# A change to a kernel

A Trainium2 kernel in raw Bass. Each change is traced through the code before it is run; then its result is given, and at the end why.

## The inputs

From the reference program:

~~~python
kernel_name = 'mk_hybrid_d2_jaxref_r8_19b6b9'
~~~

The reference program's inputs, by name, type and shape:

~~~text
L0_attn_a_hidden_states: float32 [4, 512, 256]
L0_attn_a_in_proj_w: float32 [1024, 256]
L0_attn_a_conv_w: float32 [512, 4]
L0_attn_a_conv_b: float32 [512]
L0_attn_a_x_proj_w: float32 [48, 512]
L0_attn_a_dt_proj_w: float32 [512, 16]
L0_attn_a_dt_proj_b: float32 [512]
L0_attn_a_A_log: float32 [512, 16]
L0_attn_a_D: float32 [512]
L0_attn_a_out_proj_w: float32 [256, 512]
L0_attn_b_w_atten: float32 [768, 256]
L0_attn_b_w_proj: float32 [256, 256]
L0_ffn_gate_w: float32 [32, 256]
L0_ffn_gate_b: float32 [32]
L0_ffn_w_gate: float32 [32, 256, 128]
L0_ffn_b_gate: float32 [32, 128]
L0_ffn_w_up: float32 [32, 256, 128]
L0_ffn_b_up: float32 [32, 128]
L0_ffn_w_down: float32 [32, 128, 256]
L0_ffn_b_down: float32 [32, 256]
L1_attn_a_W_qkv: float32 [256, 3072]
L1_attn_a_W_out: float32 [2048, 256]
L1_attn_a_s: float32 [1, 8, 4]
L1_attn_b_W_lat: float32 [256, 128]
L1_attn_b_b_lat: float32 [128]
L1_attn_b_W_d: float32 [256, 2048]
L1_attn_b_b_d: float32 [2048]
L1_attn_b_W_proj: float32 [2048, 256]
L1_attn_b_b_proj: float32 [256]
L1_ffn_gate_weight: float32 [128, 256]
L1_ffn_gate_up_proj: float32 [48, 192, 256]
L1_ffn_down_proj: float32 [48, 256, 96]
L1_ffn_old_to_new: int32 [128]
~~~

## The kernel

This version passes the check below. Parts that the changes do not touch are left out, as marked.

~~~python
from contextlib import ExitStack
import numpy as np
import concourse.bass as bass
from concourse import mybir
from concourse.alu_op_type import AluOpType as ALU
F32 = mybir.dt.float32
BF16 = mybir.dt.bfloat16
I32 = mybir.dt.int32
U32 = mybir.dt.uint32
ACT = mybir.ActivationFunctionType
AX = mybir.AxisListType.X
P = 128
BATCH, SEQ, D_MODEL = 4, 512, 256
TOKENS = BATCH * SEQ
TILES = TOKENS // P
TPB = SEQ // P
KC = D_MODEL // P
# ... lines 18 to 20 left out
BLK = D_INNER // P
# ... lines 22 to 26 left out
class Counter:
    def __init__(self, ctx, nc, name, base=0):
        self.sem = ctx.enter_context(nc.semaphore(name))
        self.base = base
    def at(self, n):
# ... lines 32 to 38 stand in the diff
class Steps:
    def __init__(self, eng, counter):
        self.eng, self.counter, self.n, self.loop = eng, counter, 0, 0
    def then(self, instruction):
        self.n += 1
        instruction.then_inc(self.counter.sem, 1)
        self.eng.wait_ge(self.counter.sem, self.counter.at(self.loop + self.n))
class Core:
    pass
def setup(nc, ctx, t):
    c = Core()
    c.nc, c.t, c.ctx = nc, t, ctx
    c.counters = {n: Counter(ctx, nc, n, 1) for n in FROM_ONE}
    c.x = ctx.enter_context(nc.sbuf_tensor("residual", [P, TILES * D_MODEL], F32))
    c.ident = ctx.enter_context(nc.sbuf_tensor("ident", [P, P], F32))
    c.banks = [ctx.enter_context(nc.psum_tensor(f"bank{i}", [P, 512], F32)) for i in range(8)]
    c.zeros = ctx.enter_context(nc.sbuf_tensor("zeros", [P, 512], BF16))
    c.ones = ctx.enter_context(nc.sbuf_tensor("ones", [P, P], BF16))
    return c
def counter(c, name):
    if name not in c.counters:
        c.counters[name] = Counter(c.ctx, c.nc, name)
    return c.counters[name]
def load_residual(c):
    nc = c.nc
    FILL = 8192
    loaded, made, filled = counter(c, "x_loaded"), counter(c, "const_made"), counter(c, "filled")
# ... lines 66 to 95 left out
def store_residual(c):
    nc = c.nc
    stored = counter(c, "x_stored")
# ... lines 99 to 104 left out
def layer_norm(c, xnT, xn=None, loads=None):
# ... lines 106 to 108 left out
    with ExitStack() as s:
        sb = lambda name, shape: s.enter_context(nc.sbuf_tensor(name, shape, F32, allow_name_mangling=True))
# ... lines 111 to 118 left out
        with nc.Block() as block:
# ... lines 120 to 156 left out
            def _(pe):
                for i in range(TILES):
# ... lines 159 to 161 left out
                    src = normal(i, i % 2)
                    for k in range(KC):
                        last = pe.transpose(c.banks[i % 2][:, k * P:(k + 1) * P],
# ... lines 165 to 171 left out
def mamba(c):
    nc, t = c.nc, c.t
    with ExitStack() as s:
        sb = lambda name, shape, dt=F32: s.enter_context(nc.sbuf_tensor(name, shape, dt))
# ... lines 176 to 183 left out
        loaded = counter(c, "mb_loaded")
# ... lines 185 to 187 left out
        LOADS = [
# ... lines 189 to 205 left out
        with ExitStack() as q:
            xp = q.enter_context(nc.sbuf_tensor("mb_xpad", [P, 2 * WP], F32))
            cv = q.enter_context(nc.sbuf_tensor("mb_cv", [P, 2 * SEQ], F32))
            with nc.Block() as block:
                @block.tensor
                def _(pe):
                    for eb in range(2 * BLK):
                        with pe.Fori(0, BATCH // 2) as j:
                            for u in range(2):
# ... lines 215 to 219 left out
                                for k in range(KC):
                                    last = pe.matmul(c.banks[u][:, :],
# ... lines 222 to 250 left out
                def _(dve):
# ... lines 252 to 254 left out
                    for b in range(BLK):
                        with dve.Fori(0, BATCH // 2) as j:
                            for u in range(2):
# ... lines 258 to 260 left out
                                dst = cv[:, u * SEQ:(u + 1) * SEQ]
# ... lines 262 to 287 left out
        xdbl, xkept, stored = counter(c, "mb_xdbl"), counter(c, "mb_xkept"), counter(c, "mb_bc_stored")
        dtp, dtr = counter(c, "mb_dtp"), counter(c, "mb_dtr")
        soft, summed = counter(c, "mb_soft"), counter(c, "mb_summed")
        with ExitStack() as q:
            dbl = q.enter_context(nc.sbuf_tensor("mb_dbl", [48, TOKENS], F32))
            with nc.Block() as block:
                @block.tensor
                def _(pe):
                    for b in range(BATCH):
                        if b >= 2:
                            pe.wait_ge(xkept.sem, xkept.at(b - 1))
                        for k in range(BLK):
                            last = pe.matmul(c.banks[b % 2][0:48, :], w_x[:, k * 48:(k + 1) * 48],
# ... lines 301 to 356 left out
        with nc.Block() as block:
            @block.tensor
            def _(pe):
                for i in range(TILES):
                    if i >= 2:
                        pe.wait_ge(added.sem, added.at(i - 1))
                    for k in range(BLK):
                        last = pe.matmul(c.banks[i % 2][:, 0:D_MODEL],
# ... lines 365 to 377 left out
def mamba_scan(c, xact, zgate, dt, ux, a_coef, dskip, bcT):
# ... lines 379 to 385 left out
    with ExitStack() as s:
        sb = lambda name, shape, dt=F32: s.enter_context(nc.sbuf_tensor(name, shape, dt))
# ... lines 388 to 395 left out
        for half in range(2):
            lo = half * HALF
            with nc.Block() as block:
# ... lines 399 to 411 left out
                def _(act):
                    with act.Fori(0, D_STATE // 2) as j:
                        for v in range(2 * BLK):
                            n, b = divmod(v, BLK)
                            step = j * (2 * BLK) + v
# ... lines 417 to 428 left out
                def _(pool):
                    with pool.Fori(0, D_STATE // 2) as j:
                        for v in range(2 * BLK):
                            n, b = divmod(v, BLK)
                            step = j * (2 * BLK) + v
# ... lines 434 to 444 left out
                def _(dve):
# ... lines 446 to 449 left out
                    with dve.Fori(0, D_STATE // 2) as j:
                        for v in range(2 * BLK):
                            n, b = divmod(v, BLK)
                            step = j * (2 * BLK) + v
# ... lines 454 to 480 left out
                def _(pe):
                    for k in range(8):
                        pe.matmul(c.banks[k][:, :], c.zeros[:, 0:P], c.zeros[:, :], start=True, stop=False)
                    with pe.Fori(0, D_STATE // 2) as j:
                        for v in range(2 * BLK):
                            b = v % BLK
                            pe.wait_ge(used.sem, used.at(j * (2 * BLK) + v + 1))
                            for q in range(2):
                                last = pe.matmul(c.banks[2 * b + q][:, :], c.ident[:, :],
                                                 H[v % 4][:, q * SEQ:(q + 1) * SEQ], start=False, stop=False)
                            last.then_inc(out.sem, 1)
                    for k in range(8):
                        last = pe.matmul(c.banks[k][:, :], c.zeros[:, 0:P], c.zeros[:, :], start=False, stop=True)
                    last.then_inc(summed.sem, 1)
# ... lines 495 to 498 left out
def moe(c, which):
    nc, t = c.nc, c.t
    if which == 0:
        E, K, I, ROWS, NT, cap = M0_E, M0_K, M0_I, P, M0_TILES, None
    else:
        E, K, I, ROWS, NT, cap = M1_E, M1_K, M1_I, M1_CAP, M1_E, M1_CAP
    xs, ys = t[f"scratch_xs{which}"], t[f"scratch_ys{which}"]
    GU = 2 * I
    TK = TILES * K
    EB = -(-E * TILES // 512)
    TPBANK = TILES // EB
    with ExitStack() as s:
        sb = lambda name, shape, dt=F32: s.enter_context(nc.sbuf_tensor(name, shape, dt, allow_name_mangling=True))
        slots = sb("mo_slots", [P, TK], I32)
        weights = sb("mo_weights", [P, TK])
        tile_expert = sb("mo_tile_expert", [1, NT], I32) if cap is None else None
        w_gu = sb("mo_w_gu", [P, E * KC * GU])
# ... lines 516 to 522 stand in the diff
        gate = sc("mo_gate", [P, KC * E])
        bias = sc("mo_gate_b", [P, E])
        if which == 0:
# ... lines 526 to 540 stand in the diff
            counter(c, n) for n in ("mo_made", "mo_ranked", "mo_expd", "mo_counted", "mo_moved", "mo_bsplit", "mo_bstored"))
        placed = counter(c, "mo_placed")
        with ExitStack() as q:
            sq = lambda name, shape, dt=F32: q.enter_context(nc.sbuf_tensor(name, shape, dt, allow_name_mangling=True))
            lg = sq("mo_lg", [P, TILES * E])
            iota_e = sq("mo_iota_e", [P, E])
            with ExitStack() as qq:
                xnT = qq.enter_context(nc.sbuf_tensor("mo_xnT", [P, KC * TOKENS], F32, allow_name_mangling=True))
                layer_norm(c, xnT, xn=xn, loads=loads)
                if which == 1:
                    remap_gate(c, gold, o2n, iota_e, gate, bias)
                with nc.Block() as block:
                    @block.tensor
                    def _(pe):
                        for i in range(TILES):
                            for k in range(KC):
                                last = pe.matmul(c.banks[i // TPBANK][:, (i % TPBANK) * E:(i % TPBANK + 1) * E],
                                                 xnT[:, k * TOKENS + i * P:k * TOKENS + (i + 1) * P],
                                                 gate[:, k * E:(k + 1) * E], start=(k == 0), stop=(k == KC - 1))
                        last.then_inc(logit.sem, 1)
# ... lines 561 to 590 left out
            with nc.Block() as block:
# ... lines 592 to 608 left out
                def _(pe):
                    pe.wait_ge(ranked.sem, ranked.at(1))
                    pe.wait_ge(made.sem, made.at(4))
                    for g in range(EB):
                        cut = slice(g * TPBANK * E, (g + 1) * TPBANK * E)
                        pe.matmul(c.banks[g][:, 0:TPBANK * E], upper[:, :], mask[:, cut], start=True, stop=True)
                        last = pe.matmul(c.banks[EB + g][:, 0:TPBANK * E], c.ones[:, :], mask[:, cut],
# ... lines 616 to 722 left out
            own.counted(moe.own)
            for w, n in ((placed, 2 if cap is None else 0), (made, 4), (pown, 2), (expd, 2), (ranked, 1), (counted_, 1),
                         (bsplit, 5 if which == 0 else 0), (bstored, 96 if which == 0 else 0)):
                w.counted(n)
            with nc.Block() as block:
                @block.gpsimd
                def _(pool):
                    for n in range(TK):
                        i = n // K
                        pool.indirect_dma_start(xs, bass.IndirectOffsetOnAxis(ap=slots[:, n:n + 1], axis=0),
                                                xn[:, i * D_MODEL:(i + 1) * D_MODEL], None,
                                                bounds_check=NT * ROWS - 1, oob_is_err=False) \
                            .then_inc(moved.sem, 16)
                    pool.wait_ge(moved.sem, moved.at(16 * TK))
# ... lines 737 to 743 stand in the diff
        with ExitStack() as q:
            yb = q.enter_context(nc.sbuf_tensor("mo_yb", [P, NB * D_MODEL], F32, allow_name_mangling=True))
            with nc.Block() as block:
                @block.gpsimd
                def _(pool):
# ... lines 749 to 751 left out
                    for n in range(TK):
# ... lines 753 to 755 left out
                        pool.indirect_dma_start(yb[:, u * D_MODEL:(u + 1) * D_MODEL], None, ys,
                                                bass.IndirectOffsetOnAxis(ap=slots[:, n:n + 1], axis=0),
# ... lines 758 to 775 left out
def remap_gate(c, gold, o2n, iota_e, gate, bias):
    nc = c.nc
    E = M1_E
    made, own, mm = counter(c, "rg_made"), counter(c, "rg_own"), counter(c, "rg_mm")
    with ExitStack() as s:
        sb = lambda name, shape, dt=F32: s.enter_context(nc.sbuf_tensor(name, shape, dt, allow_name_mangling=True))
        o2f, m, mb = sb("rg_o2f", [P, 1]), sb("rg_m", [P, E]), sb("rg_mb", [P, E], BF16)
        with nc.Block() as block:
            @block.gpsimd
            def _(pool):
                pool.iota(m[:, :], [[1, E]], 0, 0, allow_small_or_imprecise_dtypes=True).then_inc(made.sem, 1)
            @block.vector
            def _(dve):
                st = Steps(dve, own)
                st.then(dve.tensor_copy(o2f[:, :], o2n[:, :]))
                dve.wait_ge(made.sem, made.at(1))
# ... lines 792 to 794 left out
                for k in range(KC):
                    dve.tensor_copy(gate[:, k * E:(k + 1) * E], c.banks[k][:, 0:E])
                st.then(dve.tensor_scalar(bias[:, :], c.banks[KC][:, 0:E], 0.5, None, ALU.is_lt))
                dve.tensor_scalar(bias[:, :], bias[:, :], NEG, None, ALU.mult)
            @block.tensor
            def _(pe):
                pe.wait_ge(own.sem, own.at(3))
                for k in range(KC):
                    pe.matmul(c.banks[k][:, 0:E], gold[:, k * P:(k + 1) * P], m[:, :], start=True, stop=True)
                pe.matmul(c.banks[KC][:, 0:E], c.ones[:, :], mb[:, :], start=True, stop=True).then_inc(mm.sem, 1)
# ... lines 805 to 827 stand in the diff
                def load(i, u):
                    sp.dma_start(xr[u][:, :], xs[bass.ds(i * ROWS, ROWS), :]).then_inc(rows_in[u].sem, 16)
# ... lines 830 to 860 stand in the diff
                                         w_gu[:, bass.ds(e * (KC * GU) + k * GU, GU)],
                                         start=(k == 0), stop=(k == KC - 1 and biases is None))
                    if biases is not None:
# ... lines 864 to 875 stand in the diff
                    if biases is not None:
# ... lines 877 to 928 stand in the diff
                        dve.wait_ge(gated.sem, gated.at(i + 1))
                        dve.scalar_tensor_tensor(out=h[u][:, :], in0=up[u][:, :], scalar=1.0, in1=g[u][:, :],
                                                 op0=ALU.add, op1=ALU.mult).then_inc(hidden_done.sem, 1)
                    else:
# ... lines 933 to 953 stand in the diff
        clipped.counted(2 * NT)
        gated.counted(NT)
class Heads:
    def __init__(self, name, heads, dim, kv_heads, scale, causal, rot=0, interleaved=False, window=0):
        self.name, self.H, self.D, self.KH, self.scale, self.causal = name, heads, dim, kv_heads, scale, causal
        self.rot, self.interleaved, self.window = rot, interleaved, window
        self.HG = 4
        self.G = heads // self.HG
        self.latent = kv_heads == 1
# ... lines 963 to 966 left out
def rotate(st, a, dst, src, n, tile, cos, sin, t1, t2):
# ... lines 968 to 986 left out
def attention(c, a):
    nc, t = c.nc, c.t
    QW = a.HG * a.D
    KW = a.KH * a.D
    HD = a.H * a.D
    OC = HD // P
    UN = TPB * a.HG
    with ExitStack() as s:
        sb = lambda name, shape, dt=F32: s.enter_context(nc.sbuf_tensor(f"{a.name}_{name}", shape, dt))
# ... lines 996 to 999 left out
        at = lambda n, v: (sig[n].sem, sig[n].at(v))
        inc = lambda n: (sig[n].sem, 1)
# ... lines 1002 to 1005 left out
        LOADS = [fold(w_q, t[a.name + "_wq"]), fold(w_k, t[a.name + "_wk"]),
# ... lines 1007 to 1014 left out
        if a.latent:
            b_q, b_k, b_o = sb("b_q", [P, HD]), sb("b_k", [P, KW]), sb("b_o", [P, D_MODEL])
            LOADS += [(b_q[:, :], t["la_bq"].to_broadcast([P, HD])), (b_k[:, :], t["la_bk"].to_broadcast([P, KW])),
                      (b_o[:, :], t["la_bo"].to_broadcast([P, D_MODEL]))]
        if a.window:
            sink = sb("sink", [P, a.H])
            negsink = sb("negsink", [P, a.H])
            LOADS.append((sink[:, :], t["sinks"].to_broadcast([P, a.H])))
        def loads(sp):
            for dst, src in LOADS:
                sp.dma_start(dst, src).then_inc(sig["loaded"].sem, 16)
            sp.wait_ge(*at("loaded", 16 * len(LOADS)))
        xnT = sb("xnT", [P, KC * TOKENS])
        layer_norm(c, xnT, loads=loads)
        MW = 2 * P if a.window else P
        mask, identb = sb("mask", [P, MW], BF16), sb("identb", [P, P], BF16)
# ... lines 1031 to 1037 stand in the diff
        pT = [sb(f"pT{u}", [P, SEQ]) for u in range(2)]
        mx, nm, rs = (sb(n, [P, 2 * a.HG]) for n in ("mx", "nm", "rs"))
        es, rinv = (sb(n, [P, 2 * a.HG]) for n in ("es", "rinv"))
        yb = sb("y", [P, TPB * HD])
        yT = sb("yT", [P, OC * P])
        t1, t2 = (sb(n, [P, max(a.KH, a.HG) * 2 * a.rot]) if a.rot else None for n in ("t1", "t2"))
        SC, PT, OB, QB, TQ = c.banks[0:2], c.banks[2:4], c.banks[4:6], c.banks[6], c.banks[7]
        keys = lambda qt: (qt + 1) * P if a.causal else SEQ
        kvh = lambda g, hh: 0 if a.latent else (g * a.HG + hh if a.KH == a.H else g)
        KG = a.KH // a.KT
        with nc.Block() as block:
            @block.gpsimd
            def _(pool):
                pool.memset(mask[:, :], 0.0).then_inc(*inc("made"))
                pool.memset(identb[:, :], 0.0).then_inc(*inc("made"))
                pool.wait_ge(*at("made", 2))
                pool.affine_select(out=identb[:, :], in_=identb[:, :], compare_op=ALU.not_equal, fill=1.0,
                                   base=0, pattern=[[-1, P]], channel_multiplier=1).then_inc(*inc("made"))
                if a.window:
                    pool.memset(mask[:, :], NEG).then_inc(*inc("made"))
                    pool.wait_ge(*at("made", 4))
                    pool.affine_select(out=mask[:, :], in_=mask[:, :], compare_op=ALU.is_ge, fill=0.0,
                                       base=P, pattern=[[-1, MW]], channel_multiplier=1).then_inc(*inc("made"))
                    pool.wait_ge(*at("made", 5))
                    pool.affine_select(out=mask[:, :], in_=mask[:, :], compare_op=ALU.is_gt, fill=0.0,
                                       base=a.window - P, pattern=[[1, MW]], channel_multiplier=-1) \
                        .then_inc(*inc("made"))
# ... lines 1065 to 1073 stand in the diff
                with pe.Fori(0, BATCH) as b:
                    pe.wait_ge(*at("xkept", b + 1))
                    for i in range(TPB):
                        n = b * TPB + i
                        pe.wait_ge(*at("kput", n))
                        if not a.latent:
                            pe.wait_ge(*at("vput", n))
                        for w, bank in ((w_k, SC[0]),) + (() if a.latent else ((w_v, SC[1]),)):
                            for k in range(KC):
                                last = pe.matmul(bank[:, 0:KW], xb[:, k * SEQ + i * P:k * SEQ + (i + 1) * P],
                                                 w[:, k * KW:(k + 1) * KW], start=(k == 0), stop=(k == KC - 1))
                        last.then_inc(*inc("kvp"))
                        pe.wait_ge(*at("kput", n + 1))
                        for m in range(KG):
                            pe.wait_ge(*at("kkept", n * KG + max(m - 1, 0)))
# ... lines 1089 to 1095 stand in the diff
                        I = b * a.G + g
                        n0 = I * UN
                        def project(qt):
                            pe.wait_ge(*at("qput", I * TPB + qt))
                            for k in range(KC):
                                last = pe.matmul(QB[:, 0:QW], xb[:, k * SEQ + qt * P:k * SEQ + (qt + 1) * P],
                                                 w_q[:, bass.ds(g * QW + k * HD, QW)],
                                                 start=(k == 0), stop=(k == KC - 1))
                            last.then_inc(*inc("qp"))
                        def turn_q(qt):
                            pe.wait_ge(*at("qput", I * TPB + qt + 1))
                            pe.wait_ge(*at("qkept", I * TPB + qt))
                            carry_wait(TQ)
                            for hh in range(a.HG):
                                last = pe.transpose(TQ[0:a.D, hh * P:(hh + 1) * P], qst[:, hh * a.D:(hh + 1) * a.D],
                                                    c.ident[:, :])
                            last.then_inc(*inc("qturned"))
                        def score(u):
                            qt, hh = divmod(u, a.HG)
# ... lines 1115 to 1124 left out
                            pe.matmul(bank[:, lo:hi], identb[:, :], mask[:, MW - (hi - lo):MW],
                                      start=False, stop=True).then_inc(*inc("scored"))
                        def turn_p(u):
                            qt = u // a.HG
                            pe.wait_ge(*at("exped", n0 + u + 1))
                            if u >= 2:
                                pe.wait_ge(*at("kept_d" if u % 2 == 0 else "kept_a", I * (UN // 2) + u // 2))
                            else:
                                pe.wait_ge(*at("kept_d" if u % 2 == 0 else "kept_a", I * (UN // 2)))
                            for kb in range(keys(qt) // P):
                                last = pe.transpose(PT[u % 2][:, kb * P:(kb + 1) * P],
                                                    pr[u % 2][:, kb * P:(kb + 1) * P], c.ident[:, :])
                            last.then_inc(*inc("turned"))
                        def values(u):
                            qt, hh = divmod(u, a.HG)
                            pe.wait_ge(*at("kept_d" if u % 2 == 0 else "kept_a", I * (UN // 2) + (u // 2 + 1)))
                            if hh == 0:
                                pe.wait_ge(*at("normed", I * TPB + max(qt - 1, 0)))
# ... lines 1143 to 1154 stand in the diff
                        project(0)
                        turn_q(0)
                        pe.wait_ge(*at("kkept", (b + 1) * (TPB * KG)))
                        pe.wait_ge(*at("qkept", I * TPB + 1))
                        for u in range(UN + 2):
# ... lines 1160 to 1170 left out
                    for qt in range(TPB):
                        for m in range(-(-OC // 4)):
# ... lines 1173 to 1175 left out
                            for k in range(w):
                                last = pe.transpose(PT[m % 2][:, k * P:(k + 1) * P],
                                                    yb[:, qt * HD + (m * 4 + k) * P:qt * HD + (m * 4 + k + 1) * P],
                                                    c.ident[:, :])
                            last.then_inc(*inc("yturned"))
                        pe.wait_ge(*at("ykept", (b * TPB + qt + 1) * (-(-OC // 4))))
                        pe.wait_ge(*at("added", b * TPB + qt))
                        for k in range(OC):
                            last = pe.matmul(OB[0][:, 0:D_MODEL], yT[:, k * P:(k + 1) * P],
                                             w_o[:, k * D_MODEL:(k + 1) * D_MODEL],
                                             start=(k == 0), stop=(k == OC - 1))
                        last.then_inc(*inc("outp"))
            @block.scalar
            def _(act):
                with act.Fori(0, BATCH) as b:
                    act.wait_ge(*at("added", b * TPB))
                    act.activation(xb[:, :].rearrange("p (k n) -> p k n", k=KC),
                                   xnT[:, :].rearrange("p (k n) -> p k n", k=KC)[:, :, bass.ds(b * SEQ, SEQ)],
                                   ACT.Copy).then_inc(*inc("xkept"))
                    for i in range(TPB):
# ... lines 1196 to 1202 stand in the diff
                                           [:, m * a.KT:(m + 1) * a.KT, i * P:(i + 1) * P],
                                           PT[m % 2][0:a.D, 0:a.KT * P].rearrange("p (h n) -> p h n", h=a.KT),
                                           ACT.Copy).then_inc(*inc("kkept"))
                    with act.Fori(0, a.G) as g:
                        I = b * a.G + g
                        n0 = I * UN
                        def keep_q(qt):
                            act.wait_ge(*at("qturned", I * TPB + qt + 1))
                            act.wait_ge(*at("scored", n0 + max(qt - 1, 0) * a.HG))
                            act.activation(qT[qt % 2][:, :], TQ[0:a.D, :], ACT.Copy).then_inc(*inc("qkept"))
                        def expo(u):
                            qt, hh = divmod(u, a.HG)
                            col = (qt % 2) * a.HG + hh
                            act.wait_ge(*at("negged", n0 + u + 1))
                            act.wait_ge(*at("turned", n0 + max(u - 1, 0)))
                            act.activation(pr[u % 2][:, 0:keys(qt)], SC[u % 2][:, 0:keys(qt)], ACT.Exp,
                                           bias=nm[:, col:col + 1], scale=a.scale,
                                           accum_out=rs[:, col:col + 1]).then_inc(*inc("exped"))
                        def keep_p(u):
# ... lines 1222 to 1224 left out
                            act.activation(pT[u % 2][:, 0:keys(qt)], PT[u % 2][:, 0:keys(qt)],
                                           ACT.Copy).then_inc(*inc("kept_a"))
                        keep_q(0)
                        for u in range(UN + 1):
# ... lines 1229 to 1234 left out
                            if a.window and u % a.HG == a.HG - 1 and u < UN:
                                qt = u // a.HG
                                cut = slice((qt % 2) * a.HG, (qt % 2 + 1) * a.HG)
                                act.wait_ge(*at("own_n", (I * TPB + qt) * 3 + 1))
                                act.activation(es[:, cut], es[:, cut], ACT.Exp).then_inc(*inc("maxed"))
                    for qt in range(TPB):
                        for m in range(-(-OC // 4)):
# ... lines 1242 to 1245 left out
                            act.activation(yT[:, m * 4 * P:(m * 4 + w) * P], PT[m % 2][:, 0:w * P],
                                           ACT.Copy).then_inc(*inc("ykept"))
            @block.vector
            def _(dve):
                own = Steps(dve, sig["own_k"])
                if a.window:
                    dve.tensor_scalar(negsink[:, :], sink[:, :], -1.0, None, ALU.mult).then_inc(*inc("own_o"))
                    dve.wait_ge(*at("own_o", 1))
                with dve.Fori(0, BATCH) as b:
                    for i in range(TPB):
                        n = b * TPB + i
# ... lines 1257 to 1263 stand in the diff
                            st.loop = n
                            rotate(st, a, kst[:, :], SC[0][:, 0:KW], a.KH, i, cos, sin, t1, t2) \
                                .then_inc(*inc("kput"))
                    with dve.Fori(0, a.G) as g:
                        I = b * a.G + g
                        n0 = I * UN
                        def put_q(qt):
                            dve.wait_ge(*at("qp", I * TPB + qt + 1))
                            dve.wait_ge(*at("qturned", I * TPB + qt))
                            if a.latent:
                                dve.tensor_tensor(qst[:, :], QB[:, :], b_q[:, bass.ds(g * QW, QW)], ALU.add) \
                                   .then_inc(*inc("qput"))
                            else:
                                st = Steps(dve, sig["own_q"])
                                st.loop = I * TPB + qt
                                rotate(st, a, qst[:, :], QB[:, 0:QW], a.HG, qt, cos, sin, t1, t2) \
                                    .then_inc(*inc("qput"))
                        def maximum(u):
                            qt, hh = divmod(u, a.HG)
                            col = (qt % 2) * a.HG + hh
                            dve.wait_ge(*at("scored", n0 + u + 1))
                            dve.reduce_max(mx[:, col:col + 1], SC[u % 2][:, 0:keys(qt)], AX) \
                               .then_inc(*inc("own_o"))
# ... lines 1287 to 1291 left out
                            else:
                                dve.tensor_scalar(nm[:, col:col + 1], mx[:, col:col + 1], -a.scale, None,
                                                  ALU.mult).then_inc(*inc("negged"))
                        def keep_p(u):
# ... lines 1296 to 1298 left out
                            dve.tensor_copy(pT[u % 2][:, 0:keys(qt)], PT[u % 2][:, 0:keys(qt)]) \
                               .then_inc(*inc("kept_d"))
                        def sink_minus_max(qt):
                            cut = slice((qt % 2) * a.HG, (qt % 2 + 1) * a.HG)
                            dve.wait_ge(*at("negged", n0 + (qt + 1) * a.HG))
                            dve.tensor_tensor(es[:, cut], nm[:, cut], sink[:, bass.ds(g * a.HG, a.HG)],
                                              ALU.add).then_inc(*inc("own_n"))
                        def normalize(qt):
                            cut = slice((qt % 2) * a.HG, (qt % 2 + 1) * a.HG)
                            base = (I * TPB + qt) * 3
                            dve.wait_ge(*at("summed", n0 + (qt + 1) * a.HG))
                            if a.window:
                                dve.wait_ge(*at("maxed", I * TPB + qt + 1))
                                dve.tensor_tensor(rs[:, cut], rs[:, cut], es[:, cut], ALU.add) \
                                   .then_inc(*inc("own_n"))
                                dve.wait_ge(*at("own_n", base + 2))
                                dve.reciprocal(rinv[:, cut], rs[:, cut]).then_inc(*inc("own_n"))
                                dve.wait_ge(*at("own_n", base + 3))
                            else:
                                dve.reciprocal(rinv[:, cut], rs[:, cut]).then_inc(*inc("own_n"))
# ... lines 1319 to 1325 stand in the diff
                        for u in range(UN + 2):
                            if u < UN:
                                maximum(u)
                                if a.window and u % a.HG == a.HG - 1:
                                    sink_minus_max(u // a.HG)
# ... lines 1331 to 1336 left out
                    for qt in range(TPB):
                        n = b * TPB + qt
                        dve.wait_ge(*at("outp", n + 1))
                        at_x = c.x[:, bass.ds(b * (TPB * D_MODEL) + qt * D_MODEL, D_MODEL)]
                        if a.latent:
                            dve.tensor_tensor(at_x, at_x, b_o[:, :], ALU.add).then_inc(*inc("own_k"))
                            dve.wait_ge(*at("own_k", n + 1))
                        dve.tensor_tensor(at_x, at_x, OB[0][:, 0:D_MODEL], ALU.add).then_inc(*inc("added"))
# ... lines 1345 to 1351 stand in the diff
                own_k=TILES, own_q=0 if a.latent else NI * TPB,
                own_n=NI * TPB * (3 if a.window else 1), own_o=NI * UN + bool(a.window),
                yturned=TILES * rounds, ykept=TILES * rounds, outp=TILES, added=TILES).items():
            sig[n].counted(v)
LAYERS = ["mamba", "moe0", "rotary", "moe0", "sinks", "moe1", "latent", "moe1"]
STAGES = {"mamba": mamba, "moe0": lambda c: moe(c, 0), "moe1": lambda c: moe(c, 1),
          "rotary": lambda c: attention(c, ROTARY), "sinks": lambda c: attention(c, SINKS),
          "latent": lambda c: attention(c, LATENT)}
# ... lines 1360 to 1416 left out
~~~

## The check

Each version is built for the chip and then run in the instruction-level simulator with its race detector on. The run must end, and the outputs must be finite and agree with the reference within bounds. A version can fail by a data race, a semaphore race, a deadlock, NaN or inf, wrong values, a read of memory that it has not written, or a refusal by the build. The simulator fills memory that was never written with NaN and refuses most reads of bytes that still belong to an earlier tile.

## Change 1, to the kernel above

~~~diff
--- before.py
+++ after.py
@@ -32,7 +32,8 @@
         return self.base + n
     def counted(self, n):
         self.base += n
-FROM_ONE = ("mb_fetched", "mb_conved", "mb_acted", "sc_scanned", "sc_out", "ex_rows_out0", "ex_rows_out1",
+FROM_ONE = ("mb_fetched", "mb_conved", "mb_acted", "sc_scanned", "sc_out", "ex_rows_out0", "ex_rows_out1", "ex_rows_out2",
+            "ex_rows_out3",
             "ex_y_kept") + tuple("at_" + n for n in (
                 "kput", "vput", "kturned", "kkept", "qput", "qturned", "qkept", "scored", "exped", "turned",
                 "kept_d", "kept_a", "summed", "normed", "ykept", "outp", "added"))
@@ -516,7 +517,7 @@
         w_dn = sb("mo_w_dn", [I, E * D_MODEL])
         if which == 0:
             b_gu, b_dn = sb("mo_b_gu", [3, E * GU], BF16), sb("mo_b_dn", [3, E * D_MODEL], BF16)
-        loaded = counter(c, "mo_loaded")
+        loaded, weights_in = counter(c, "mo_loaded"), counter(c, "mo_weights_in")
         scope = s.enter_context(ExitStack())
         sc = lambda name, shape, dt=F32: scope.enter_context(nc.sbuf_tensor(name, shape, dt, allow_name_mangling=True))
         xn = sc("mo_xn", [P, TILES * D_MODEL])
@@ -526,15 +527,17 @@
             braw = sc("mo_braw", [E, GU + D_MODEL])
         else:
             gold, o2n = sc("mo_gold", [M1_OLD, D_MODEL]), sc("mo_o2n", [M1_OLD, 1], I32)
-        LOADS = [(w_gu[:, :], t[f"w_gu{which}"]), (w_dn[:, :], t[f"w_dn{which}"])]
+        WEIGHTS = [(w_gu[:, :], t[f"w_gu{which}"]), (w_dn[:, :], t[f"w_dn{which}"])]
         if which == 0:
-            LOADS += [(gate[:, :].rearrange("p (k e) -> p k e", k=KC), t["gate0T"].rearrange("(k p) e -> p k e", p=P)),
+            LOADS = [(gate[:, :].rearrange("p (k e) -> p k e", k=KC), t["gate0T"].rearrange("(k p) e -> p k e", p=P)),
                       (bias[:, :], t["gate_b"].to_broadcast([P, E])), (braw[:, :], t["b_all"])]
         else:
-            LOADS += [(gold[:, :], t["gate1"]), (o2n[:, :], t["o2n"])]
+            LOADS = [(gold[:, :], t["gate1"]), (o2n[:, :], t["o2n"])]
         def loads(sp):
             for dst, src in LOADS:
                 sp.dma_start(dst, src).then_inc(loaded.sem, 16)
+            for dst, src in WEIGHTS:
+                sp.dma_start(dst, src).then_inc(weights_in.sem, 16)
             sp.wait_ge(loaded.sem, loaded.at(16 * len(LOADS)))
         logit, ldone, own, pown = (counter(c, n) for n in ("mo_logit", "mo_ldone", "mo_own", "mo_pown"))
         made, ranked, expd, counted_, moved, bsplit, bstored = (
@@ -737,7 +740,9 @@
             moved.counted(16 * TK)
         scope.close()
         loaded.counted(16 * len(LOADS))
-        experts(c, which, E, I, ROWS, NT, xs, ys, w_gu, w_dn, (b_gu, b_dn) if which == 0 else None, tile_expert)
+        experts(c, which, E, I, ROWS, NT, xs, ys, w_gu, w_dn, (b_gu, b_dn) if which == 0 else None, tile_expert,
+                (weights_in.sem, weights_in.at(16 * len(WEIGHTS))))
+        weights_in.counted(16 * len(WEIGHTS))
         NB = 16
         fetched = [counter(c, f"mo_fetched{i}") for i in range(NB)]
         added = counter(c, "mo_added")
@@ -805,23 +810,33 @@
     made.counted(1)
     own.counted(4)
     mm.counted(1)
-def experts(c, which, E, I, ROWS, NT, xs, ys, w_gu, w_dn, biases, tile_expert):
+def experts(c, which, E, I, ROWS, NT, xs, ys, w_gu, w_dn, biases, tile_expert, weights_in):
     nc = c.nc
     GU = 2 * I
-    rows_in = [counter(c, f"ex_rows_in{u}") for u in range(2)]
-    rows_out = [counter(c, f"ex_rows_out{u}") for u in range(2)]
+    NR = 4
+    rows_in = [counter(c, f"ex_rows_in{u}") for u in range(NR)]
+    rows_out = [counter(c, f"ex_rows_out{u}") for u in range(NR)]
     x_turned, x_kept, gate_done, clipped, act_done, gated, hidden_done, h_turned, h_kept, down_done, y_kept = (
         counter(c, "ex_" + n) for n in ("x_turned", "x_kept", "gate_up", "clipped", "act", "gated", "hidden",
                                        "h_turned", "h_kept", "down", "y_kept"))
+    def steps(eng, step):
+        for i in range(NR):
+            step(i, i)
+        with eng.Fori(0, NT // NR - 2) as j:
+            for v in range(NR):
+                step(j * NR + (NR + v), v)
+        for i in range(NT - NR, NT + NR):
+            step(i, i % NR)
+    def exists(i):
+        return not isinstance(i, int) or 0 <= i < NT
     with ExitStack() as s:
         sb = lambda name, shape, dt=F32: s.enter_context(nc.sbuf_tensor(name, shape, dt, allow_name_mangling=True))
-        xr = [sb(f"ex_xr{u}", [ROWS, D_MODEL]) for u in range(2)]
+        xr = [sb(f"ex_xr{u}", [ROWS, D_MODEL]) for u in range(NR)]
+        yo = [sb(f"ex_yo{u}", [ROWS, D_MODEL]) for u in range(NR)]
         xT = [sb(f"ex_xT{u}", [P, KC * ROWS]) for u in range(2)]
         g, up, sg, h = ([sb(f"ex_{n}{u}", [ROWS, I]) for u in range(2)] for n in ("g", "up", "sg", "h"))
         hT = [sb(f"ex_hT{u}", [I, ROWS]) for u in range(2)]
-        yo = [sb(f"ex_yo{u}", [ROWS, D_MODEL]) for u in range(2)]
         XT, GUB, HT, YB = (c.banks[2 * k:2 * k + 2] for k in range(4))
-        PAIRS = NT // 2
         with nc.Block() as block:
             @block.sync
             def _(sp):
@@ -830,31 +845,36 @@
                 def store(i, u):
                     sp.wait_ge(y_kept.sem, y_kept.at(i + 1))
                     sp.dma_start(ys[bass.ds(i * ROWS, ROWS), :], yo[u][:, :]).then_inc(rows_out[u].sem, 16)
-                for u in range(2):
+                def turn(i, u):
+                    sp.wait_ge(x_turned.sem, x_turned.at(i + 1))
+                    load(i + NR, u)
+                for u in range(NR):
                     load(u, u)
-                with sp.Fori(0, PAIRS - 1) as j:
-                    for u in range(2):
-                        sp.wait_ge(x_turned.sem, x_turned.at(j * 2 + (u + 1)))
-                        load(j * 2 + (u + 2), u)
-                        store(j * 2 + u, u)
-                for u in range(2):
-                    store(NT - 2 + u, u)
-                for u in range(2):
-                    sp.wait_ge(rows_out[u].sem, rows_out[u].at(16 * PAIRS))
+                for u in range(NR):
+                    turn(u, u)
+                with sp.Fori(0, NT // NR - 2) as j:
+                    for u in range(NR):
+                        turn(j * NR + (u + NR), u)
+                        store(j * NR + u, u)
+                for i in range(NT - 2 * NR, NT):
+                    store(i, i % NR)
+                for u in range(NR):
+                    sp.wait_ge(rows_out[u].sem, rows_out[u].at(16 * (NT // NR)))
             @block.tensor
             def _(pe):
-                def turn_x(u, arrivals):
-                    pe.wait_ge(rows_in[u].sem, rows_in[u].at(arrivals))
+                def turn_x(i, phase):
+                    u, r = phase % 2, phase % NR
+                    pe.wait_ge(rows_in[r].sem, rows_in[r].at(i * (16 // NR) + (NR - r) * (16 // NR)))
                     for k in range(KC):
-                        last = pe.transpose(XT[u][:, k * ROWS:(k + 1) * ROWS], xr[u][:, k * P:(k + 1) * P],
+                        last = pe.transpose(XT[u][:, k * ROWS:(k + 1) * ROWS], xr[r][:, k * P:(k + 1) * P],
                                             c.ident[0:ROWS, 0:ROWS])
                     last.then_inc(x_turned.sem, 1)
                 def expert_of(i):
                     if tile_expert is None:
                         return i
                     return pe.value_load(tile_expert[0:1, bass.ds(i, 1)], min_val=0, max_val=E - 1)
-                def gate_up(i, u):
-                    e = expert_of(i)
+                def gate_up(i, phase):
+                    u, e = phase % 2, expert_of(i)
                     pe.wait_ge(x_kept.sem, x_kept.at(i + 1))
                     for k in range(KC):
                         last = pe.matmul(GUB[u][0:ROWS, 0:GU], xT[u][:, k * ROWS:(k + 1) * ROWS],
@@ -864,12 +884,14 @@
                         last = pe.matmul(GUB[u][0:ROWS, 0:GU], c.ones[0:3, 0:ROWS],
                                          biases[0][:, bass.ds(e * GU, GU)], start=False, stop=True)
                     last.then_inc(gate_done.sem, 1)
-                def down(i, u, copied):
-                    e = expert_of(i)
+                def turn_h(i, phase):
+                    u = phase % 2
                     pe.wait_ge(hidden_done.sem, hidden_done.at(i + 1))
                     pe.transpose(HT[u][0:I, 0:ROWS], h[u][:, :], c.ident[0:ROWS, 0:ROWS]) \
                       .then_inc(h_turned.sem, 1)
-                    pe.wait_ge(y_kept.sem, y_kept.at(copied))
+                def down(i, phase):
+                    u, e = phase % 2, expert_of(i)
+                    pe.wait_ge(y_kept.sem, y_kept.at(i - 1))
                     pe.wait_ge(h_kept.sem, h_kept.at(i + 1))
                     last = pe.matmul(YB[u][0:ROWS, 0:D_MODEL], hT[u][:, :],
                                      w_dn[:, bass.ds(e * D_MODEL, D_MODEL)], start=True, stop=(biases is None))
@@ -877,52 +899,57 @@
                         last = pe.matmul(YB[u][0:ROWS, 0:D_MODEL], c.ones[0:3, 0:ROWS],
                                          biases[1][:, bass.ds(e * D_MODEL, D_MODEL)], start=False, stop=True)
                     last.then_inc(down_done.sem, 1)
-                turn_x(0, 16)
-                gate_up(0, 0)
-                turn_x(1, 16)
-                with pe.Fori(0, PAIRS - 1) as j:
-                    for v in range(2):
-                        gate_up(j * 2 + (v + 1), 1 - v)
-                        turn_x(v, j * 16 + 32)
-                        down(j * 2 + v, v, j * 2)
-                gate_up(NT - 1, 1)
-                for u in range(2):
-                    down(NT - 2 + u, u, NT - 3 + u)
+                def step(i, phase):
+                    if exists(i + 1):
+                        turn_x(i + 1, phase + 1)
+                    if exists(i - 2):
+                        turn_h(i - 2, phase - 2)
+                    if exists(i):
+                        gate_up(i, phase)
+                    if exists(i - 3):
+                        down(i - 3, phase - 3)
+                pe.wait_ge(*weights_in)
+                turn_x(0, 0)
+                steps(pe, step)
             @block.scalar
             def _(act):
-                def keep_x(i, u):
+                def keep_x(i, phase):
+                    u = phase % 2
                     act.wait_ge(x_turned.sem, x_turned.at(i + 1))
                     act.activation(xT[u][:, :], XT[u][:, 0:KC * ROWS], ACT.Copy).then_inc(x_kept.sem, 1)
-                def gate_act(i, u):
+                def gate_act(i, phase):
+                    u = phase % 2
                     if which == 0:
                         act.wait_ge(clipped.sem, clipped.at(i * 2 + 1))
                         act.activation(sg[u][:, :], g[u][:, :], ACT.Sigmoid, scale=1.702).then_inc(act_done.sem, 1)
                     else:
                         act.wait_ge(gate_done.sem, gate_done.at(i + 1))
                         act.activation(sg[u][:, :], GUB[u][0:ROWS, 0:I], ACT.Silu).then_inc(act_done.sem, 1)
-                def keep_h(i, u):
+                def keep_h(i, phase):
+                    u = phase % 2
                     act.wait_ge(h_turned.sem, h_turned.at(i + 1))
                     act.activation(hT[u][:, :], HT[u][0:I, 0:ROWS], ACT.Copy).then_inc(h_kept.sem, 1)
+                def step(i, phase):
+                    if exists(i + 1):
+                        keep_x(i + 1, phase + 1)
+                    if exists(i - 2):
+                        keep_h(i - 2, phase - 2)
+                    if exists(i):
+                        gate_act(i, phase)
                 keep_x(0, 0)
-                gate_act(0, 0)
-                keep_x(1, 1)
-                with act.Fori(0, PAIRS - 1) as j:
-                    for v in range(2):
-                        gate_act(j * 2 + (v + 1), 1 - v)
-                        keep_x(j * 2 + (v + 2), v)
-                        keep_h(j * 2 + v, v)
-                gate_act(NT - 1, 1)
-                for u in range(2):
-                    keep_h(NT - 2 + u, u)
+                steps(act, step)
             @block.vector
             def _(dve):
-                def hidden(i, u):
+                def clip(i, phase):
+                    u = phase % 2
                     dve.wait_ge(gate_done.sem, gate_done.at(i + 1))
+                    dve.tensor_scalar(g[u][:, :], GUB[u][0:ROWS, 0:I], 7.0, None, ALU.min) \
+                       .then_inc(clipped.sem, 1)
+                    dve.tensor_scalar(up[u][:, :], GUB[u][0:ROWS, I:GU], -7.0, 7.0, ALU.max, ALU.min) \
+                       .then_inc(clipped.sem, 1)
+                def hidden(i, phase):
+                    u = phase % 2
                     if which == 0:
-                        dve.tensor_scalar(g[u][:, :], GUB[u][0:ROWS, 0:I], 7.0, None, ALU.min) \
-                           .then_inc(clipped.sem, 1)
-                        dve.tensor_scalar(up[u][:, :], GUB[u][0:ROWS, I:GU], -7.0, 7.0, ALU.max, ALU.min) \
-                           .then_inc(clipped.sem, 1)
                         dve.wait_ge(clipped.sem, clipped.at(i * 2 + 2))
                         dve.wait_ge(act_done.sem, act_done.at(i + 1))
                         dve.tensor_tensor(g[u][:, :], g[u][:, :], sg[u][:, :], ALU.mult).then_inc(gated.sem, 1)
@@ -933,21 +960,22 @@
                         dve.wait_ge(act_done.sem, act_done.at(i + 1))
                         dve.tensor_tensor(h[u][:, :], sg[u][:, :], GUB[u][0:ROWS, I:GU], ALU.mult) \
                            .then_inc(hidden_done.sem, 1)
-                def keep_y(i, u, stored):
-                    dve.wait_ge(rows_out[u].sem, rows_out[u].at(stored))
+                def keep_y(i, phase):
+                    u, r = phase % 2, phase % NR
+                    dve.wait_ge(rows_out[r].sem, rows_out[r].at(i * (16 // NR) - r * (16 // NR)))
                     dve.wait_ge(down_done.sem, down_done.at(i + 1))
-                    dve.tensor_copy(yo[u][:, :], YB[u][0:ROWS, 0:D_MODEL]).then_inc(y_kept.sem, 1)
-                hidden(0, 0)
-                with dve.Fori(0, PAIRS - 1) as j:
-                    for v in range(2):
-                        hidden(j * 2 + (v + 1), 1 - v)
-                        keep_y(j * 2 + v, v, j * 16)
-                hidden(NT - 1, 1)
-                for u in range(2):
-                    keep_y(NT - 2 + u, u, 16 * (PAIRS - 1))
-    for u in range(2):
-        rows_in[u].counted(16 * PAIRS)
-        rows_out[u].counted(16 * PAIRS)
+                    dve.tensor_copy(yo[r][:, :], YB[u][0:ROWS, 0:D_MODEL]).then_inc(y_kept.sem, 1)
+                def step(i, phase):
+                    if exists(i) and which == 0:
+                        clip(i, phase)
+                    if exists(i - 4):
+                        keep_y(i - 4, phase)
+                    if exists(i):
+                        hidden(i, phase)
+                steps(dve, step)
+    for u in range(NR):
+        rows_in[u].counted(16 * (NT // NR))
+        rows_out[u].counted(16 * (NT // NR))
     for w in (x_turned, x_kept, gate_done, act_done, hidden_done, h_turned, h_kept, down_done, y_kept):
         w.counted(NT)
     if which == 0:
@@ -1031,7 +1059,8 @@
         xb = sb("xb", [P, KC * SEQ])
         kst = sb("kst", [P, KW])
         kT = sb("kT", [a.D, a.KH * SEQ])
-        vv = sb("v", [P, TPB * KW])
+        VW = KW + P - a.D
+        vv = sb("v", [P, TPB * VW])
         qst = sb("qst", [P, QW])
         qT = [sb(f"qT{u}", [a.D, a.HG * P]) for u in range(2)]
         pr = [sb(f"p{u}", [P, SEQ]) for u in range(2)]
@@ -1065,9 +1094,12 @@
                 else:
                     pool.affine_select(out=mask[:, :], in_=mask[:, :], compare_op=ALU.is_ge, fill=NEG,
                                        base=0, pattern=[[-1, P]], channel_multiplier=1).then_inc(sig["made"].sem, 3)
+                if VW > KW:
+                    pool.memset(vv[:, :].rearrange("p (t n) -> p t n", t=TPB)[:, :, KW:], 0.0) \
+                        .then_inc(*inc("made"))
             @block.tensor
             def _(pe):
-                pe.wait_ge(*at("made", 6))
+                pe.wait_ge(*at("made", 6 + (VW > KW)))
                 def carry_wait(bank):
                     if a.D == 64:
                         pe.matmul(bank[:, 0:1], c.zeros[:, 0:P], c.zeros[:, 0:1], start=True, stop=True)
@@ -1089,7 +1121,7 @@
                             carry_wait(PT[m % 2])
                             for hh in range(a.KT):
                                 h = m * a.KT + hh
-                                src = vv[:, i * KW:(i + 1) * KW] if a.latent else kst[:, h * a.D:(h + 1) * a.D]
+                                src = vv[:, i * VW:i * VW + KW] if a.latent else kst[:, h * a.D:(h + 1) * a.D]
                                 last = pe.transpose(PT[m % 2][0:a.D, hh * P:(hh + 1) * P], src, c.ident[:, :])
                             last.then_inc(*inc("kturned"))
                     with pe.Fori(0, a.G) as g:
@@ -1143,12 +1175,12 @@
                             nb = keys(qt) // P
                             for kb in range(nb):
                                 if a.latent:
-                                    v = vv[:, kb * KW:(kb + 1) * KW]
+                                    v = vv[:, kb * VW:kb * VW + P]
                                 elif a.KH == a.H:
-                                    v = vv[:, bass.ds(g * (a.HG * a.D) + (kb * KW + hh * a.D), a.D)]
+                                    v = vv[:, bass.ds(g * (a.HG * a.D) + (kb * VW + hh * a.D), P)]
                                 else:
-                                    v = vv[:, bass.ds(g * a.D + kb * KW, a.D)]
-                                last = pe.matmul(OB[qt % 2][:, hh * a.D:(hh + 1) * a.D],
+                                    v = vv[:, bass.ds(g * a.D + kb * VW, P)]
+                                last = pe.matmul(OB[qt % 2][:, hh * P:(hh + 1) * P],
                                                  pT[u % 2][:, kb * P:(kb + 1) * P], v,
                                                  start=(kb == 0), stop=(kb == nb - 1))
                             last.then_inc(*inc("summed"))
@@ -1196,7 +1228,7 @@
                         n = b * TPB + i
                         if not a.latent:
                             act.wait_ge(*at("kvp", n + 1))
-                            act.activation(vv[:, i * KW:(i + 1) * KW], SC[1][:, 0:KW], ACT.Copy).then_inc(*inc("vput"))
+                            act.activation(vv[:, i * VW:i * VW + KW], SC[1][:, 0:KW], ACT.Copy).then_inc(*inc("vput"))
                         for m in range(KG):
                             act.wait_ge(*at("kturned", n * KG + m + 1))
                             act.activation(kT[:, :].rearrange("p (h n) -> p h n", h=a.KH)
@@ -1257,7 +1289,7 @@
                         dve.wait_ge(*at("kvp", n + 1))
                         dve.wait_ge(*at("kturned", n * KG))
                         if a.latent:
-                            dve.tensor_tensor(vv[:, i * KW:(i + 1) * KW], SC[0][:, 0:KW], b_k[:, :], ALU.add) \
+                            dve.tensor_tensor(vv[:, i * VW:i * VW + KW], SC[0][:, 0:KW], b_k[:, :], ALU.add) \
                                .then_inc(*inc("kput"))
                         else:
                             st = Steps(dve, sig["own_k"])
@@ -1319,7 +1351,7 @@
                                 dve.wait_ge(*at("own_n", I * TPB + qt + 1))
                             dve.tensor_tensor(
                                 yb[:, bass.ds(g * QW + qt * HD, QW)].rearrange("p (h d) -> p h d", h=a.HG),
-                                OB[qt % 2][:, 0:QW].rearrange("p (h d) -> p h d", h=a.HG),
+                                OB[qt % 2][:, :].rearrange("p (h d) -> p h d", h=a.HG)[:, :, 0:a.D],
                                 rinv[:, cut].rearrange("p (h o) -> p h o", o=1).to_broadcast([P, a.HG, a.D]),
                                 ALU.mult).then_inc(*inc("normed"))
                         put_q(0)
@@ -1345,7 +1377,7 @@
         NI = BATCH * a.G
         rounds = -(-OC // 4)
         for n, v in dict(
-                loaded=16 * len(LOADS), made=6, xkept=BATCH, kvp=TILES, kput=TILES, vput=0 if a.latent else TILES,
+                loaded=16 * len(LOADS), made=6 + (VW > KW), xkept=BATCH, kvp=TILES, kput=TILES, vput=0 if a.latent else TILES,
                 kturned=TILES * KG, kkept=TILES * KG, qp=NI * TPB, qput=NI * TPB, qturned=NI * TPB, qkept=NI * TPB,
                 scored=NI * UN, negged=NI * UN, exped=NI * UN, turned=NI * UN, kept_d=NI * UN // 2,
                 kept_a=NI * UN // 2, summed=NI * UN, normed=NI * TPB, maxed=NI * TPB if a.window else 0,
~~~

### Trace

1. Hunks in order.
 - `FROM_ONE` gains `ex_rows_out2`, `ex_rows_out3`.
 - `moe`: new counter `mo_weights_in`; the `w_gu` and `w_dn` loads move to `WEIGHTS`; its wait pair goes to `experts`.
 - `experts`: four `xr`, `yo`, `rows_in`, `rows_out`; new `steps`; sync, tensor, scalar and vector bodies rewritten; `counted` changed.
 - `attention`: `vv` row becomes `VW = KW + P - a.D`; the pad is zeroed under `made`; the value matmul takes P columns into `OB[..][:, hh*P:(hh+1)*P]`; `normalize` reads a strided view.

2. Are the weights in before use? `loads` issues two DMAs, 32 increments, and SP waits only on `loaded`. The printed readers of `w_gu` and `w_dn` are PE in `gate_up` and `down`, both after `pe.wait_ge(*weights_in)`. The wait is for the full 32 (64 on a second layer), so sharing one semaphore between two DMAs is harmless. The buffers belong to `s`, which outlives `scope`. Lines 616 to 722 are left out; the printed lines show no earlier reader.

3. `steps` coverage with NT=16: prologue i=0..3; Fori trips 2, i=4..11; tail i=12..19. In general the loop ends at 4(NT/4-3)+4+3 = NT-5 and the tail starts at NT-4. `exists` is true for symbolic i, and there i-4>=0 and i+1<=NT-4. NT must divide by 4; the constants are left out.

4. Loads and stores. SP loads 0..3, then turns 0..3 load 4..7, then trip j waits for x_turned of 4j+4+u, loads 4j+8+u and stores 4j+u. For NT=16, j=1 loads 12..15 and stores 4..7; the tail stores 8..15. Each slot gets NT/4 loads and NT/4 stores, matching `counted(16 * (NT // NR))`.

5. Wait values. `turn_x`: tile i=4k+r waits 16k+4r+(4-r)*4 = 16(k+1), exactly its own arrival. Phase+1=4 gives r=0, correct. `keep_y(i-4, phase)` has r=(i-4)%4 and waits 16k, the k stores that used this `yo` slot. Reload of `xr[r]` follows `x_turned` of the old tile, and its `rows_in` has no other DMA in flight. Store i+4 needs keep_y(i+4), which waited for store i. No mixed increments.

6. PSUM and SBUF reuse across engines, PE step i: turn_x(i+1), turn_h(i-2), gate_up(i), down(i-3).
 - XT[(i+1)%2]: its reader keep_x(i-1) finished, because gate_up(i-1) waited x_kept for i-1.
 - xT[(i+1)%2] written by keep_x(i+1) after x_turned(i+1), which follows gate_up(i-1) on PE; the Trainium skill (TensorE: Matmul & The Clock Gate) states that matmuls start and complete in program order.
 - GUB[i%2]: readers of tile i-2 are closed by turn_h(i-2) waiting hidden_done.
 - HT[i%2]: down(i-4) in step i-1 waited h_kept for i-4. hT: turn_h(i-2) follows down(i-4).
 - YB: down(i) waits `y_kept.at(i - 1)`, so tile i-2 has been copied.

7. Vector and scalar buffers. For which=0, clip(i) writes g after hidden(i-2), which waited act_done(i-2), and after its own wait on gate_done(i), where gate_up(i) follows turn_h(i-2), which waited hidden_done(i-2); gate_act(i) overwrites sg after clipped(2i+1), issued behind hidden(i-2) on the FIFO engine. For which=1, gate_act(i) waits gate_done(i), and gate_up(i) follows turn_h(i-2), which waited hidden_done(i-2); sg is free. h[i%2] is read by turn_h(i-2), before gate_done(i). ACT and DVE never read one GUB together: hidden waits act_done.

8. Deadlock? DVE step i: clip(i), keep_y(i-4), hidden(i). keep_y(i-4) needs down(i-4), PE step i-1, which needs h_kept(i-4) from ACT step i-2, y_kept(i-6) and gate_up(i-1) with x_kept(i-1), also ACT step i-2. ACT's gate_act(i-3) needs clip(i-3), earlier. All point backwards. SP's load of tile n sits behind store n-9, while PE at turn n has needed no later store than about n-11. Tail: down(NT-1) at NT+2, keep_y(NT-1) at NT+3, both present.

9. Does down(0) wait for a bad value? `y_kept.at(-1)` with base 1 is 0 on the first layer, and base-1 later. A wait for at least 0 is met at once, and YB[0] has no prior reader in this block. The printed counters waited on at count zero are kept at base 1, so a builder dislike of zero is conceivable; no line shows one. `rows_out2` and `rows_out3` need the initial increment; its lines are left out, and `setup` builds counters from the whole tuple.

10. Value matmul bounds. Last head: kb*VW + (KH-1)*D + 128 = kb*VW + KW - D + 128 = (kb+1)*VW, inside the row. Latent: `QB[:, :]` against `b_q[.., QW]` makes QW=512 and D=128, so VW=KW and no pad. Output columns hh*128 up to 512 fill one bank.

11. Pad bytes: without the memset nothing in `attention` would write them before the P-wide read of `vv`. Pool zeroes them and PE waits `made` at 7; both mask branches sum to 6, plus 1. ACT and DVE write only `i*VW:i*VW+KW`, disjoint from the pad. The extra columns read from a neighbouring head lie in the same tile row, already written by the same instruction.

12. `OB` grouping: each head's start clears bits, but earlier heads' groups are complete and data stays, as the Trainium skill (PSUM) states. Reuse still waits `normed` at hh==0. `normalize` takes [P,4,D] from head offsets hh*128, matching the new layout. Output projection reuses OB[0] behind waits partly left out, over columns the bank already held.

13. Space and names: `xr` and `yo` add 4 KiB, while `scope` is already closed; `vv` adds 1 KiB for D=64. Five semaphores are added. More `value_load` calls are unrolled; register handling is not shown.

14. Forecast: no fault was followed to a failure. The riskiest new access is the P-wide read of `vv` into the pad, closed by `pe.wait_ge(*at("made", 6 + (VW > KW)))`. Residual risk is in the zero-valued wait, the register count and NT's divisibility. A pass is expected.

Verdict before the run: it passes the check (chance of passing: 80 in 100).

### Result

The version passed the check.

## Why change 1 passed

A near version deadlocked:

~~~text
DeadlockException: Deadlock detected!
simulate(): machine quiescent with 12 timeline(s) still parked — deadlock:
  Core 0: SP waits for DVE, DVE waits for PE, PE waits for SP.
  The program has branches, so an instruction said to be still to come may never run.
  Core 0: SP is stuck at I-16264 (FusedRegOps, just before kernel.py:847): ex_y_kept (Sem109) is 1 and must be >= 2. DVE I-4006 (TensorCopy, kernel.py:963) would add 1, but comes 4 instructions after I-3996, where DVE is stuck; 47 more instructions would add to it.
[cut]
~~~

From that version to this one:

~~~diff
--- before.py
+++ after.py
@@ -846,13 +846,17 @@
                     sp.wait_ge(y_kept.sem, y_kept.at(i + 1))
                     sp.dma_start(ys[bass.ds(i * ROWS, ROWS), :], yo[u][:, :]).then_inc(rows_out[u].sem, 16)
+                def turn(i, u):
+                    sp.wait_ge(x_turned.sem, x_turned.at(i + 1))
+                    load(i + NR, u)
                 for u in range(NR):
                     load(u, u)
-                with sp.Fori(0, NT // NR - 1) as j:
+                for u in range(NR):
+                    turn(u, u)
+                with sp.Fori(0, NT // NR - 2) as j:
                     for u in range(NR):
-                        sp.wait_ge(x_turned.sem, x_turned.at(j * NR + (u + 1)))
-                        load(j * NR + (u + NR), u)
+                        turn(j * NR + (u + NR), u)
                         store(j * NR + u, u)
-                for u in range(NR):
-                    store(NT - NR + u, u)
+                for i in range(NT - 2 * NR, NT):
+                    store(i, i % NR)
                 for u in range(NR):
                     sp.wait_ge(rows_out[u].sem, rows_out[u].at(16 * (NT // NR)))
~~~

The easiest place to break is SP's single queue, where each store's wait also holds back every later load. For `which == 0`, `keep_y(0)` sits in DVE step 4 behind `clip(4, …)`. That clip needs `gate_up(4)`, which PE issues after `turn_x(5)`, so store 0 cannot be issued until tile 5 is loaded.

The near version's loop issued load 4, store 0, then load 5. SP waited in `store(0)`, DVE likely at the gate wait of `clip(4, …)`, and PE likely at the arrival wait of `turn_x(5, …)`. The message gives the same ring, SP, DVE, PE, SP, with `ex_y_kept` at 1 where 2 is needed, and the TensorCopy I-4006 four instructions after the stuck I-3996. The message names no tile for PE.

The passing version runs `turn(u, u)` four times first, so loads 0 to 7 precede any store. Its loop calls `turn(j * NR + (u + NR), u)` before `store(j * NR + u, u)`, so load n follows store n-9 instead of n-5. Store n needs load n+5, which sits behind only store n-4, and the chain points backwards.

The deciding rule comes from the code and the message: a wait on a queue holds all that follows it, and no cycle may close through it. With `which == 1` there is no clip ahead of `keep_y`, so this cycle does not form (not run separately).

On a chip. No chip run of this version is shown, and a pass in the simulator leaves that open.

The trace in hindsight. The forecast was right. Step 8 came nearest: it found load n behind store n-9 and correctly counted n-11 as the store PE has already needed. It left out the tight link: `clip(i)` stands before `keep_y(i-4)` and needs `gate_up(i)`, hence `turn_x(i+1)` and load i+1. So the deadlock risk was closed only in part, and step 14 named the `vv` pad as the riskiest place instead. 

The pass settles step 9's wait at 0 and the initial increments, step 3's divisibility of NT, and step 13's space and register doubts, for this simulator and build. Steps 2, 3, 9, 12 and 13 leaned partly on left-out lines.

To carry over. When a software pipeline is deepened and one queue issues both loads and stores, work out which later load each store's producer needs, counting the waits placed ahead of that producer on its own engine, and check that the load is issued before that store.
